# A change to a kernel

A Trainium2 kernel in raw Bass. Each change is traced through the code before it is run; then its result is given, and at the end why.

## The inputs

From the reference program:

~~~python
kernel_name = 'mk_perceiver_d4_seqx_r8_1b890d'
~~~

The reference program's inputs, by name, type and shape:

~~~text
x: float32 [1, 64, 128]
ctx_768: float32 [1, 6272, 96]
mask_BxS_bf1: bool [1, 64]
mask_BxS2_bf1: bool [1, 6272]
L0_xattn_Wq: float32 [128, 128]
L0_xattn_bq: float32 [128]
L0_xattn_Wk: float32 [96, 128]
L0_xattn_bk: float32 [128]
L0_xattn_Wv: float32 [96, 128]
L0_xattn_bv: float32 [128]
L0_xattn_Wo: float32 [128, 128]
L0_xattn_bo: float32 [128]
L0_xattn_ln_gamma: float32 [128]
L0_xattn_ln_beta: float32 [128]
L0_attn_ln0_g: float32 [128]
L0_attn_ln0_b: float32 [128]
L0_attn_ln1_g: float32 [128]
L0_attn_ln1_b: float32 [128]
L0_attn_time_decay: float32 [128]
L0_attn_time_first: float32 [128]
L0_attn_tm_k: float32 [128]
L0_attn_tm_v: float32 [128]
L0_attn_tm_r: float32 [128]
L0_attn_Wk: float32 [128, 128]
L0_attn_Wv: float32 [128, 128]
L0_attn_Wr: float32 [128, 128]
L0_attn_Wo: float32 [128, 128]
L0_attn_cm_k: float32 [128]
L0_attn_cm_r: float32 [128]
L0_attn_Wck: float32 [128, 512]
L0_attn_Wcv: float32 [512, 128]
L0_attn_Wcr: float32 [128, 128]
L0_ffn_w_router: float32 [128, 8]
L0_ffn_w1: float32 [8, 128, 512]
L0_ffn_b1: float32 [8, 512]
L0_ffn_w2: float32 [8, 512, 128]
L0_ffn_b2: float32 [8, 128]
L1_xattn_Wq: float32 [128, 128]
L1_xattn_bq: float32 [128]
L1_xattn_Wk: float32 [128, 96]
L1_xattn_bk: float32 [128]
L1_xattn_Wv: float32 [128, 96]
L1_xattn_bv: float32 [128]
L1_xattn_Wo: float32 [128, 128]
L1_xattn_bo: float32 [128]
L1_attn_w_qkv: float32 [128, 192]
L1_attn_w_o: float32 [128, 128]
L1_ffn_clip_x: float32 [1]
L1_ffn_clip_down: float32 [1]
L1_ffn_w_gate: float32 [352, 128]
L1_ffn_w_up: float32 [352, 128]
L1_ffn_w_down: float32 [128, 352]
L2_xattn_Wq: float32 [128, 128]
L2_xattn_Wk: float32 [96, 128]
L2_xattn_Wv: float32 [96, 128]
L2_xattn_W_film_in: float32 [128, 256]
L2_xattn_b_film_in: float32 [256]
L2_xattn_W_film_out: float32 [128, 256]
L2_xattn_b_film_out: float32 [256]
L2_xattn_g_norm_in: float32 [128]
L2_xattn_b_norm_in: float32 [128]
L2_xattn_g_norm_out: float32 [128]
L2_xattn_b_norm_out: float32 [128]
L2_xattn_g_ffn: float32 [128]
L2_xattn_b_ffn: float32 [128]
L2_xattn_W1: float32 [128, 512]
L2_xattn_b1: float32 [512]
L2_xattn_W2: float32 [512, 128]
L2_xattn_b2: float32 [128]
L2_xattn_log_dt: float32 [128]
L2_xattn_A_re: float32 [128, 64]
L2_xattn_A_im: float32 [128, 64]
L2_xattn_C_re: float32 [128, 64]
L2_xattn_C_im: float32 [128, 64]
L2_xattn_D_skip: float32 [128]
L2_xattn_mod_gate: float32 []
L2_attn_w_q: float32 [128, 128]
L2_attn_b_q: float32 [128]
L2_attn_w_k: float32 [128, 128]
L2_attn_b_k: float32 [128]
L2_attn_w_v: float32 [128, 128]
L2_attn_b_v: float32 [128]
L2_attn_w_o: float32 [128, 128]
L2_attn_b_o: float32 [128]
L2_ffn_in_proj_w: float32 [384, 128]
L2_ffn_in_proj_b: float32 [384]
L2_ffn_out_proj_w: float32 [128, 128]
L2_ffn_out_proj_b: float32 [128]
L2_ffn_ln1_g: float32 [128]
L2_ffn_ln1_b: float32 [128]
L2_ffn_ln2_g: float32 [128]
L2_ffn_ln2_b: float32 [128]
L2_ffn_w_group: float32 [128, 4]
L2_ffn_b_group: float32 [4]
L2_ffn_w_expert: float32 [4, 128, 2]
L2_ffn_b_expert: float32 [4, 2]
L2_ffn_w1: float32 [8, 128, 256]
L2_ffn_b1: float32 [8, 256]
L2_ffn_w2: float32 [8, 256, 128]
L2_ffn_b2: float32 [8, 128]
L3_xattn_Wq: float32 [128, 128]
L3_xattn_bq: float32 [128]
L3_xattn_Wkv: float32 [256, 96]
L3_xattn_bkv: float32 [256]
L3_xattn_Wo: float32 [128, 128]
L3_xattn_bo: float32 [128]
L3_attn_w_dec_attn: float32 [128, 128]
L3_attn_w_out: float32 [128, 256]
L3_attn_b_out: float32 [128]
L3_ffn_Wfc_s: float32 [128, 512]
L3_ffn_bfc_s: float32 [512]
L3_ffn_Wproj_s: float32 [512, 128]
L3_ffn_bproj_s: float32 [128]
L3_ffn_Wr: float32 [128, 8]
L3_ffn_Wfc: float32 [8, 128, 512]
L3_ffn_bfc: float32 [8, 512]
L3_ffn_Wproj: float32 [8, 512, 128]
L3_ffn_bproj: float32 [8, 128]
~~~

## The kernel

This version passes the check below. Parts that the changes do not touch are left out, as marked.

~~~python
from contextlib import ExitStack
from itertools import count, islice
import concourse.bass as bass
from concourse import mybir
import numpy as np
F32 = mybir.dt.float32
BF16 = mybir.dt.bfloat16
F16 = mybir.dt.float16
I32 = mybir.dt.int32
U8 = mybir.dt.uint8
ACT = mybir.ActivationFunctionType
ALU = mybir.AluOpType
AX_X = mybir.AxisListType.X
T = 64
C = 128
H = 16
DH = C // H
G = 4
HG = H // G
KEYS = 6272
CTX = 96
KT_TILES = KEYS // 128
CHUNK = 512
CHUNKS = -(-KEYS // CHUNK)
SUPER = 896
SUPERS = KEYS // SUPER
TPS = SUPER // 128
HALF = SUPER // 2
E = 8
# ... lines 30 to 35 left out
LN_EPS = 1e-5
SCALE = DH ** -0.5
# ... lines 38 to 43 stand in the diff
EARLY1 = [4, 2, 4, 2, 0]
EARLY3 = [2, 1, 1, 0, 4, 0, 2, 2, 2]
MAX_SUPERS = [3, 2, 2]
BIAS_ROW = 4096.0
QUERY_GAIN = 2.0 ** 9
# ... lines 49 to 90 left out
SMALL = ["consts", "l0x", "l0a", "l0f", "l1x", "l1a", "l1f", "l2x", "l2a", "l2f", "l3x", "l3a", "l3f"]
def width(pack):
    return sum(cols for _, _, cols in PACKS[pack])
def column(pack, name):
    at = 0
    for n, rows, cols in PACKS[pack]:
# ... lines 97 to 102 left out
        self.sem, self.base, self.order, self.sent = sem, 0, [], 0
    def stage(self, *names):
        assert self.sent == len(self.order), self.order[self.sent:]
        self.base += len(self.order)
        self.order, self.sent = list(names), 0
    def mark(self, name):
        assert self.order[self.sent] == name, (self.order[self.sent], name)
        self.sent += 1
        return self.sem, 1
    def at(self, name):
        return self.sem, self.base + self.order.index(name) + 1
class Chain:
    def __init__(self, engine, sem):
        self.engine, self.sem, self.n = engine, sem, 0
    def __call__(self, ins):
        self.n += 1
        ins.then_inc(self.sem, 1)
        self.engine.wait_ge(self.sem, self.n)
def spread(ap, axis, shape):
    return ap.unsqueeze(axis).to_broadcast(shape)
class Memory:
    def __init__(self, nc, ctx, dram):
        self.nc, self.ctx, self.dram = nc, ctx, dram
        def sb(name, shape, dt=F32):
            return ctx.enter_context(nc.sbuf_tensor(name, shape, dt))
        self.sem = lambda name: ctx.enter_context(nc.semaphore(name))
        self.homes = {}
        self.psum = ctx.enter_context(nc.psum_tensor("psum", [128, 8, 512], F32))
        self.x = sb("x", [T, C])
        self.wide = sb("wide", [128, 2 * KEYS])
        self.ctx_t = sb("ctx_t", [CTX + 2, KEYS])
        self.ring = sb("ring", [128, KT_TILES * CTX])
        self.values = sb("values", [128, KT_TILES * TILE_VALUES + 32 - PAIR])
        self.value_pairs = self.values[:, 0:KT_TILES * TILE_VALUES].rearrange("p (n r) -> p n r", r=PAIR)
        self.experts = sb("experts", [128, width("experts3")])
        self.ctx_top = sb("ctx_top", [CTX + 1, SUPERS + 1])
        self.rows = sb("rows", [T, width("rows")])
        self.packs = {}
# ... lines 141 to 150 left out
        self.ones = sb("ones", [128, 128])
        self.kernel_reversed = sb("kernel_reversed", [C, T])
        self.xn = sb("xn", [T, C])
        self.stats = sb("stats", [T, 6])
# ... lines 155 to 161 stand in the diff
        self.pool_done = Events(self.sem("pool_done"))
        self.ones_row = self.sem("ones_row")
# ... lines 164 to 169 left out
    def w(self, pack, name):
        at, rows, cols = column(pack, name)
        return self.packs[pack][0:rows, at:at + cols]
    def row(self, name):
        at, _, cols = column("rows", name)
        return self.rows[:, at:at + cols]
# ... lines 176 to 179 left out
def dve_moments(mem, source, event, slot=0):
    nc, step = mem.nc, mem.dve_step
# ... lines 182 to 188 left out
def dve_normalised(mem, out, source, when):
    mem.nc.vector.wait_ge(*mem.pool_done.at(when))
    return mem.nc.vector.tensor_scalar(out, source, mem.moments[:, 0:1], mem.rstd[:, 1:2],
                                       ALU.subtract, ALU.mult)
def load_context(mem, sp):
# ... lines 194 to 201 stand in the diff
    pool.memset(mem.value_pairs[:, :, 2 * DH:PAIR], 1.0).then_inc(event, 1)
class EarlyValues:
    def __init__(self, mem, pack):
        self.mem, self.pack = mem, pack
        self.projected, self.copied = mem.sem(f"{pack}_early_projected"), mem.sem(f"{pack}_early_copied")
        self.units_projected = self.units_copied = 0
    def tiles(self, unit):
        first = unit // 2 * TPS + unit % 2 * 4
        tiles = range(first, first + (3 if unit % 2 else 4))
        return tiles, self.mem.psum[:, 5 + unit % 2, 0:len(tiles) * C]
    def pe(self, pe, count):
        for unit in range(self.units_projected, self.units_projected + count):
# ... lines 214 to 220 stand in the diff
                last = self.mem.nc.tensor.matmul(
                    bank[:, i * C:(i + 1) * C], self.mem.ctx_t[0:CTX + 1, t * 128:(t + 1) * 128],
# ... lines 223 to 225 left out
    def act(self, act, count):
        for unit in range(self.units_copied, self.units_copied + count):
            tiles, bank = self.tiles(unit)
            act.wait_ge(self.projected, unit + 1)
            self.mem.nc.scalar.activation(
                self.mem.value_pairs[:, tiles[0] * PAIRS:(tiles[-1] + 1) * PAIRS, 0:2 * DH],
                bank.rearrange("p (n r) -> p n r", r=2 * DH), ACT.Identity).then_inc(self.copied, 1)
        self.units_copied += count
def load_pack(mem, sp, pack):
    sp.dma_start(mem.packs[pack][:, :], mem.dram[pack]).then_inc(mem.loaded[pack], 16)
def load_later(mem, sp):
    for pack in ["l0a", "l0f"]:
        load_pack(mem, sp, pack)
    sp.dma_start(mem.experts[:, 0:width("experts0")], mem.dram["experts0"]).then_inc(mem.loaded["experts0"], 16)
    for pack in ["l1x", "l1a", "l1f", "l3f"]:
        load_pack(mem, sp, pack)
def stage_load(mem):
    nc, dram = mem.nc, mem.dram
    constants_set = mem.sem("constants_set")
    with nc.Block(no_gpsimd_drain=True) as block:
# ... lines 246 to 252 stand in the diff
                .then_inc(mem.loaded["rows_first"], 16)
            load_context(mem, sp)
        @block.vector
# ... lines 256 to 262 stand in the diff
    step = mem.dve_step
    pack = "l0x"
    ps = mem.psum
    ident = mem.w("consts", "ident")
    four_heads = mem.w("consts", "four_heads")
    NUMERATOR_BANK, DEN_BANK, Y_BANK, O_BANK = 1, 2, 0, 3
    RING, PROBS = 2, 4
    HALVES = 2 * SUPERS
# ... lines 271 to 291 stand in the diff
    parts_of_keys = mem.experts[:, 0:KEYS].bitcast(F16).rearrange("p (u n k) -> p u n k", u=SUPERS, n=2)
    probs = mem.ring[:, 0:PROBS * H * T].rearrange("p (b n) -> p b n", b=PROBS)
# ... lines 294 to 296 left out
    with ExitStack() as local:
        def sb(name, shape, dt=F32):
            return local.enter_context(nc.sbuf_tensor(f"{pack}_{name}", shape, dt))
        keys_abs = sb("keys_abs", [CTX + 1, C])
        key_gain, exp_gain = sb("key_gain", [C, 1]), sb("exp_gain", [C, 1])
        bound, power, inverse = sb("bound", [C, 1]), sb("power", [C, 1]), sb("inverse", [C, 1])
        zeros16 = sb("zeros16", [1, 4 * T], BF16)
        xnT = sb("xnT", [C, T])
        QT = sb("QT", [C, T])
        Qbd = sb("Qbd", [C, HG, T])
        Q_high, Q_low = sb("Q_high", [C, HG * T], F16), sb("Q_low", [C, HG * T], F16)
        Q_stack = sb("Q_stack", [C, G, HG * T], F16)
        OT = sb("OT", [C, 2, T])
        weighed, rden = sb("weighed", [C, 2, 2, T]), sb("rden", [C, 2, T])
        residual = sb("residual", [T, C])
# ... lines 312 to 317 stand in the diff
            @block.sync
            def _(sp):
                sp.dma_start(mem.packs["consts"][:, CONSTS_FIRST:], mem.dram["consts"][:, CONSTS_FIRST:])\
                    .then_inc(mem.loaded["consts"], 16)
# ... lines 322 to 336 stand in the diff
            def _(pe):
                def keys(n):
                    if n >= 2:
                        pe.wait_ge(low_ready, n - 1)
                        pe.wait_ge(squares_ready, n - 1)
                    nc.tensor.matmul(ps[:, 1 + n % 2, 0:HALF], mem.w(pack, "Wk"),
                                     mem.ctx_t[0:CTX + 1, n * HALF:(n + 1) * HALF], start=True, stop=True)\
                        .then_inc(keys_projected, 1)
                def values(u):
                    if u >= 2:
                        pe.wait_ge(values_copied, u - 1)
                    for j in range(TPS):
                        key = u * SUPER + j * 128
                        last = nc.tensor.matmul(ps[:, 4 + 2 * (u % 2) + j // 4, (j % 4) * C:(j % 4 + 1) * C],
                                                mem.ctx_t[0:CTX + 1, key:key + 128], mem.w(pack, "Wv"),
                                                start=True, stop=True)
                    last.then_inc(values_projected, 1)
# ... lines 354 to 402 stand in the diff
                        last = nc.tensor.matmul(ps[:, 4 + pair + g // 2, (g % 2) * 256:(g % 2 + 1) * 256],
                                                stack[0:STACK, u, g, j * 128:(j + 1) * 128],
                                                Q_stack[0:STACK, g, :], start=True, stop=True)
                    last.then_inc(scores_ready, 1)
                def weigh(t):
                    pe.wait_ge(probs_ready, t + 1)
                    for pair in range(PAIRS):
                        quarter, half, at = pair % 4, pair // 4, t * TILE_VALUES + pair * PAIR
                        last = nc.tensor.matmul(
                            ps[32 * quarter:32 * quarter + 32, O_BANK, 128 * half:128 * half + 128],
                            mem.values[:, at:at + 32], probs[:, t % PROBS, 2 * T * pair:2 * T * (pair + 1)],
                            start=False, stop=t == KT_TILES - 1 and half == 1)
                    last.then_inc(pv_done, 1)
# ... lines 416 to 425 stand in the diff
                for t in range(0, KT_TILES, 2):
                    pair = range(t, min(t + 2, KT_TILES))
# ... lines 428 to 434 stand in the diff
                pe.wait_ge(*dve_done.at("weighed"))
                for a in range(2):
                    nc.tensor.matmul(ps[:, DEN_BANK, 0:2 * T], own_sum[:, a, :], weighed[:, a, :, :],
                                     start=a == 0, stop=a == 1)
                for a in range(2):
# ... lines 440 to 445 stand in the diff
                                            stop=b == 1)
                last.then_inc(*pe_done.mark("projected"))
            @block.scalar
            def _(act):
                def square(n):
                    u, half = n // 2, slice((n % 2) * HALF, (n % 2 + 1) * HALF)
# ... lines 452 to 456 left out
                def high(n):
                    u, half = n // 2, slice((n % 2) * HALF, (n % 2 + 1) * HALF)
                    nc.scalar.activation(parts_of_keys[:, u, 0, half], ps[:, 1 + n % 2, 0:HALF], ACT.Identity,
                                         scale=key_gain[:, :]).then_inc(high_ready, 1)
                def copy_values(u):
                    bank = 4 + 2 * (u % 2)
                    act.wait_ge(values_projected, u + 1)
                    nc.scalar.activation(mem.value_pairs[:, u * TPS * PAIRS:(u + 1) * TPS * PAIRS, 0:2 * DH],
# ... lines 465 to 483 stand in the diff
                        act.wait_ge(scales_ready, u + 1)
# ... lines 485 to 490 left out
                    if j in (3, 5) and u + AHEAD < SUPERS:
# ... lines 492 to 507 stand in the diff
            @block.vector
            def _(dve):
                v = nc.vector
                def high(n):
                    u, half = n // 2, slice((n % 2) * HALF, (n % 2 + 1) * HALF)
                    dve.wait_ge(squares_ready, n + 1)
                    v.tensor_scalar(parts_of_keys[:, u, 0, half], ps[:, 1 + n % 2, 0:HALF], key_gain[:, :], None,
                                    ALU.mult).then_inc(high_ready, 1)
                def low(n):
                    u, half = n // 2, slice((n % 2) * HALF, (n % 2 + 1) * HALF)
                    dve.wait_ge(high_ready, n + 1)
# ... lines 519 to 528 stand in the diff
                                    ALU.mult).then_inc(scales_ready, 1)
                def context_top(piece):
                    dve.wait_ge(mem.loaded[f"ctx{piece}"], 16)
                    for u in range(*CTX_PIECES[piece]):
                        ins = v.tensor_reduce(mem.ctx_top[:, u:u + 1], mem.ctx_t[0:CTX + 1, u * SUPER:(u + 1) * SUPER],
                                              AX_X, ALU.max, apply_absolute_value=True)
                    return ins
# ... lines 536 to 538 left out
                dve.wait_ge(mem.loaded[pack], 16)
# ... lines 540 to 607 stand in the diff
                    .then_inc(*dve_done.mark("weighed"))
# ... lines 609 to 621 left out
def stage_long_attention(mem, level):
    nc = mem.nc
    pe_done, act_done, dve_done, pool_done = mem.pe_done, mem.act_done, mem.dve_done, mem.pool_done
    step = mem.dve_step
    pack = f"l{level}x"
    ps = mem.psum
    ident = mem.w("consts", "ident")
    four_heads = mem.w("consts", "four_heads")
# ... lines 630 to 632 left out
    HALVES = 2 * SUPERS
    STACK = 98
    BATCHES = [(0, 2), (2, 4), (4, 6), (6, 7)]
    PER_BATCH = 13
    N_CHUNKS = len(MAX_SUPERS)
# ... lines 638 to 640 left out
    first = [(n, s) for n in range(2 * MAX_SUPERS[0]) for s in range(2)]
# ... lines 642 to 659 left out
    def sem(name):
        return mem.sem(f"{pack}_{name}")
    keys_projected, high_ready, low_ready = sem("keys_projected"), sem("high_ready"), sem("low_ready")
    stacked = [sem(f"stacked{b}") for b in range(len(BATCHES))]
# ... lines 664 to 671 left out
    def stacked_with(u):
        return stacked[next(b for b, (lo, hi) in enumerate(BATCHES) if lo <= u < hi)], 16 * PER_BATCH
# ... lines 674 to 677 left out
    stack = mem.wide[:, :].bitcast(F16).rearrange("p (u g k) -> p u g k", u=SUPERS, g=G)
    parts_of_keys = mem.experts[:, 0:KEYS].bitcast(F16).rearrange("p (u n k) -> p u n k", u=SUPERS, n=2)
# ... lines 680 to 686 left out
    with ExitStack() as local:
        def sb(name, shape, dt=F32):
            return local.enter_context(nc.sbuf_tensor(f"{pack}_{name}", shape, dt))
        key_gain, query_gain = sb("key_gain", [C, 1]), sb("query_gain", [C, 1])
        exp_gain, gain = sb("exp_gain", [C, 1]), sb("gain", [C, 1])
        power, inverse = sb("power", [C, 1]), sb("inverse", [C, 1])
        q_top, q_top1 = sb("q_top", [C, 1]), sb("q_top1", [1, 1])
        spare = mem.experts[:, KEYS:KEYS + 12 * T]
        keys_abs = spare[0:CTX + 1, 10 * T:12 * T]
        xnT, QT = spare[:, 0:T], spare[:, T:2 * T]
        Qbd = spare[:, 2 * T:6 * T].rearrange("p (h t) -> p h t", t=T)
        Q_high, Q_low = spare[:, 6 * T:8 * T].bitcast(F16), spare[:, 8 * T:10 * T].bitcast(F16)
        Q_stack = sb("Q_stack", [STACK, N_CHUNKS, G, HG * T], F16)
# ... lines 700 to 709 left out
        weighed, rden = sb("weighed", [C, 2, 2, T]), sb("rden", [C, 2, T])
        residual = sb("residual", [T, C])
        with nc.Block(no_gpsimd_drain=True) as block:
            @block.sync
            def _(sp):
                for b, (lo, hi) in enumerate(BATCHES):
                    sp.wait_ge(high_ready, 2 * hi)
                    sp.wait_ge(low_ready, 2 * hi)
                    for g in range(G):
                        for block_row, part in enumerate([0, 1, 0]):
                            sp.dma_start(stack[32 * block_row:32 * block_row + 32, lo:hi, g, :],
                                         parts_of_keys[32 * g:32 * g + 32, lo:hi, part, :]).then_inc(stacked[b], 16)
                    sp.dma_start(stack[96:98, lo:hi, :, :], mem.dram["bias_rows"][:, lo:hi, :, :])\
                        .then_inc(stacked[b], 16)
# ... lines 724 to 769 left out
                nc.tensor.transpose(ps[0:C, 0, 0:T], mem.xn[:, :], ident[0:T, 0:T]).then_inc(*pe_done.mark("xnT"))
                project_more(1)
                pe.wait_ge(*dve_done.at("xnT"))
                nc.tensor.matmul(ps[0:C, 0, 256:320], mem.w(pack, "Wq"), xnT[:, :], start=True, stop=True)\
# ... lines 774 to 909 left out
            def _(pool):
                pool_rstd(mem, "var", "rstd")
# ... lines 912 to 953 left out
                v.tensor_copy(xnT[:, :], ps[0:C, 0, 0:T]).then_inc(*dve_done.mark("xnT"))
# ... lines 955 to 1076 left out
                    v.tensor_copy(gathered, last_sums).then_inc(*dve_done.mark("weighed"))
# ... lines 1078 to 1085 left out
def stage_rwkv(mem):
    nc = mem.nc
    pe_done, act_done, dve_done, pool_done = mem.pe_done, mem.act_done, mem.dve_done, mem.pool_done
    step = mem.dve_step
    ps = mem.psum
    ident = mem.w("consts", "ident")
# ... lines 1092 to 1096 left out
    def w(name):
        return mem.w("l0a", name)
    with ExitStack() as local:
        def sb(name, shape, dt=F32):
            return local.enter_context(nc.sbuf_tensor("l0a_" + name, shape, dt))
# ... lines 1102 to 1170 left out
            def _(pool):
                pool_rstd(mem, "var", "rstd")
                pool_rstd(mem, "a_var", "a_rstd")
                pool_rstd(mem, "c_var", "c_rstd")
# ... lines 1175 to 1251 left out
        self.mem, self.name, self.n, self.chunks, self.function = mem, name, experts, hidden // C, function
# ... lines 1253 to 1265 left out
        lo, hi = b * self.per_bank, min(self.n, (b + 1) * self.per_bank)
# ... lines 1267 to 1279 left out
        mem, nc = self.mem, self.mem.nc
# ... lines 1281 to 1286 left out
        mem, nc, w = self.mem, self.mem.nc, self.chunks
# ... lines 1288 to 1311 left out
        mem, v = self.mem, self.mem.nc.vector
# ... lines 1313 to 1326 left out
        mem, v, ch = self.mem, self.mem.nc.vector, self.chunks
# ... lines 1328 to 1339 left out
        mem = self.mem
# ... lines 1341 to 1343 left out
    v, step = mem.nc.vector, mem.dve_step
# ... lines 1345 to 1352 left out
    v, step = mem.nc.vector, mem.dve_step
# ... lines 1354 to 1357 left out
def stage_topk_experts(mem, level):
    nc = mem.nc
    pe_done, act_done, dve_done, pool_done = mem.pe_done, mem.act_done, mem.dve_done, mem.pool_done
    step = mem.dve_step
    name = f"l{level}f"
    n_experts = E + (level == 3)
    ps = mem.psum
# ... lines 1365 to 1371 left out
    with ExitStack() as local:
        def sb(label, shape, dt=F32):
            return local.enter_context(nc.sbuf_tensor(f"{name}_{label}", shape, dt))
        experts = Experts(mem, sb, name, n_experts, HID, ACT.Gelu_apprx_tanh, (w1, w2))
        xnT = sb("xnT", [C, T])
        scores, top, total = sb("scores", [T, E]), sb("top", [T, 1]), sb("total", [T, 1])
        padded, work, best, mask = sb("padded", [T, 16]), sb("work", [T, 16]), sb("best", [T, 8]), sb("mask", [T, E])
# ... lines 1379 to 1393 left out
            def _(act):
                act.wait_ge(*dve_done.at("scores"))
                nc.scalar.activation(padded[:, 0:E], scores[:, :], ACT.Exp).then_inc(*act_done.mark("exp"))
                experts.act_hidden(act)
            @block.gpsimd
            def _(pool):
                pool_rstd(mem, "var", "rstd")
# ... lines 1401 to 1407 left out
                v.tensor_copy(xnT[:, :], ps[0:C, 0, 0:T]).then_inc(*dve_done.mark("xnT"))
# ... lines 1409 to 1433 left out
        self.mem, self.mask = mem, mask
        self.QT, self.KT, self.V = sb("QT", [C, T]), sb("KT", [C, T]), sb("V", [T, C])
        at = iter(range(self.RING, mem.ring.shape[1], HG * T))
# ... lines 1437 to 1439 left out
        self.Qbd, self.weighted, self.S, self.P = ring(1), ring(1), ring(2), ring(2)
# ... lines 1441 to 1444 left out
        nc, mem, ps = self.mem.nc, self.mem, self.mem.psum
# ... lines 1446 to 1467 left out
        mem = self.mem
# ... lines 1469 to 1471 left out
        mem, shape = self.mem, [C, HG, T]
# ... lines 1473 to 1476 left out
        mem, v, step, ps = self.mem, self.mem.nc.vector, self.mem.dve_step, self.mem.psum
# ... lines 1478 to 1503 left out
    pe_done, act_done, dve_done, pool_done = mem.pe_done, mem.act_done, mem.dve_done, mem.pool_done
    step, ps = mem.dve_step, mem.psum
    ident = mem.w("consts", "ident")
# ... lines 1507 to 1515 left out
        xnT = sb("xnT", [C, T])
        qkv = sb("qkv", [T, (QK + G) * DH])
        squares, unit = sb("squares", [T, QK, DH]), sb("unit", [T, QK, DH])
        sums, norms, half = sb("sums", [T, QK]), sb("norms", [T, QK]), sb("half", [T, QK])
# ... lines 1520 to 1523 left out
            def _(sp):
                sp.wait_ge(mem.mask_row, 1)
                sp.dma_start(mem.ctx_t[CTX + 1:CTX + 2, :].rearrange("o (n k) -> o n k", n=KT_TILES), mem.mask_bias[:, :])\
                    .then_inc(mem.loaded["mask"], 16)
# ... lines 1528 to 1530 left out
                nc.tensor.transpose(ps[0:C, 0, 0:T], mem.xn[:, :], ident[0:T, 0:T]).then_inc(*pe_done.mark("xnT"))
# ... lines 1532 to 1544 left out
            def _(act):
                heads.act(act)
            @block.gpsimd
            def _(pool):
                pool_rstd(mem, "var", "rstd")
                pool_power(mem, norms[:, :], sums[:, :], half[:, :], dve_done.at("squares"), "norms")
# ... lines 1551 to 1560 left out
                v.tensor_copy(xnT[:, :], ps[0:C, 0, 0:T]).then_inc(*dve_done.mark("xnT"))
# ... lines 1562 to 1565 left out
                v.tensor_reduce(sums[:, :], squares[:, :, :], AX_X, ALU.add).then_inc(*dve_done.mark("squares"))
# ... lines 1567 to 1591 left out
    pe_done, act_done, dve_done, pool_done = mem.pe_done, mem.act_done, mem.dve_done, mem.pool_done
    step, ps = mem.dve_step, mem.psum
    ident = mem.w("consts", "ident")
# ... lines 1595 to 1655 left out
            def _(act):
                act.wait_ge(mem.loaded["l1f"], 16)
                at, _, _ = column("l1f", "clip_x")
                nc.scalar.activation(clips[:, :], mem.packs["l1f"][:, at:at + 2], ACT.Exp, scale=-1.0)\
                    .then_inc(*act_done.mark("clips"))
                act.wait_ge(*pe_done.at("gate_up"))
                nc.scalar.activation(silu[:, :], ps[0:T, 5, 0:FFQ], ACT.Silu).then_inc(*act_done.mark("silu"))
            @block.gpsimd
            def _(pool):
                pool_rstd(mem, "var", "rstd")
# ... lines 1666 to 1729 left out
    pe_done, act_done, dve_done, pool_done = mem.pe_done, mem.act_done, mem.dve_done, mem.pool_done
    step, ps = mem.dve_step, mem.psum
# ... lines 1732 to 1737 left out
    def w(name):
        return mem.w("l2a", name)
# ... lines 1740 to 1747 left out
            def _(sp):
                sp.dma_start(mem.experts[:, 0:width("experts2")], mem.dram["experts2"])\
                    .then_inc(mem.loaded["experts2"], 16)
# ... lines 1751 to 1766 left out
            def _(act):
                heads.act(act)
                early.act(act, sum(EARLY3[0:4]))
            @block.gpsimd
            def _(pool):
                pool_rstd(mem, "var", "rstd")
                pool_value_ones(mem, mem.value_ones)
                pool.wait_ge(mem.value_ones, 2)
# ... lines 1775 to 1806 left out
    def w(name):
        return mem.w("l2f", name)
# ... lines 1809 to 1852 left out
            def _(act):
                heads.act(act)
                early.act(act, sum(EARLY3[4:8]))
                act.wait_ge(*dve_done.at("scores"))
                nc.scalar.activation(exps[:, :], scores[:, :], ACT.Exp).then_inc(*act_done.mark("gate_exps"))
                early.act(act, EARLY3[8])
                experts.act_hidden(act)
            @block.gpsimd
            def _(pool):
                pool_rstd(mem, "var", "rstd")
                pool_rstd(mem, "mid_var", "mid_rstd")
                pool_rstd(mem, "out_var", "out_rstd")
# ... lines 1865 to 1967 left out
            def _(act):
                act.wait_ge(*dve_done.at("less_max"))
                nc.scalar.activation(P[:, :], S[:, :], ACT.Exp, accum_out=total[:, :])\
                    .then_inc(*act_done.mark("exps"))
                act.wait_ge(*dve_done.at("out"))
                nc.scalar.activation(out[:, :], out[:, :], ACT.Tanh).then_inc(*act_done.mark("tanh"))
            @block.gpsimd
            def _(pool):
                pool_rstd(mem, "var", "rstd")
# ... lines 1977 to 2033 left out
        def w(name):
            return mem.w("l2x", name)
# ... lines 2036 to 2154 left out
    def w(name):
        return mem.w("l2x", name)
# ... lines 2157 to 2187 left out
            def _(sp):
                for name in ["l2a", "l2f", "l3a"]:
                    load_pack(mem, sp, name)
                sp.dma_start(token8[:, :], mem.dram["token_mask"].to_broadcast([C, T])).then_inc(masks_loaded, 16)
                sp.dma_start(ctx_tiles, mem.dram["ctx_tiles"]).then_inc(tiles_loaded, 16)
                sp.wait_ge(tiles_loaded, 16)
# ... lines 2194 to 2293 left out
            def _(pool):
                pool_rstd(mem, "var", "rstd")
                pool_rstd(mem, "a_var", "a_rstd")
                state_kernel.pool(pool)
                pool_rstd(mem, "x_mid_var", "h_rstd")
                pool_rstd(mem, "out_var", "out_rstd")
# ... lines 2300 to 2411 left out
        def _(sp):
            sp.dma_start(mem.dram["out"], mem.x[:, :]).then_inc(stored, 16)
            sp.wait_ge(stored, 16)
            for pack in SMALL:
                sp.wait_ge(mem.loaded[pack], 16)
# ... lines 2417 to 2568 left out
~~~

## The check

Each version is built for the chip and then run in the instruction-level simulator with its race detector on. The run must end, and the outputs must be finite and agree with the reference within bounds. A version can fail by a data race, a semaphore race, a deadlock, NaN or inf, wrong values, a read of memory that it has not written, or a refusal by the build. The simulator fills memory that was never written with NaN and refuses most reads of bytes that still belong to an earlier tile. The race detector takes semaphore waits and drains, with what follows from them, as order. Queue order serves between TensorE's matmuls and transposes, except in the row-tile case below; on another engine it does not order a compute instruction's write after an earlier compute instruction's read, whatever the distance. It also counts as data races, when nothing orders them, two engines on one PSUM bank and 32-partition quadrant, reads included; two matmuls from different row tiles of one tiling mode into one bank and quadrant; and two Pool instructions in which different Q7 cores both read or both write the same 16 partitions, the cores being counted from each operand's start partition. A wait on an engine's compute instruction covers its earlier compute instructions. Most reads of SBUF or PSUM bytes last written under another tensor's name are refused, padding included.

## Change 1, to the kernel above

~~~diff
--- before.py
+++ after.py
@@ -38,6 +38,7 @@
 LOWEST = -3.0e38
 CTX_PIECES = [(0, 2), (2, 4), (4, 6), (6, 7)]
 CONSTS_FIRST = 128 + HG
+WARMING = 5
 PAIRS = H // 2
 PAIR = 2 * DH + 1
 TILE_VALUES = PAIRS * PAIR
@@ -155,7 +156,7 @@
         self.moments = sb("moments", [T, 2])
         self.rstd = sb("rstd", [T, 2])
         self.loaded = {p: self.sem("loaded_" + p) for p in
-                       SMALL + ["x", "consts_first", "rows_first", "ctx0", "ctx1", "ctx2", "ctx3", "mask", "rows", "experts0", "experts2", "experts3"]}
+                       SMALL + ["x", "consts_first", "rows_first", "l0x_rest", "ctx0", "ctx1", "ctx2", "ctx3", "mask", "rows", "experts0", "experts2", "experts3"]}
         self.pe_done = Events(self.sem("pe_done"))
         self.act_done = Events(self.sem("act_done"))
         self.dve_done = Events(self.sem("dve_done"))
@@ -194,8 +195,12 @@
     for n, (lo, hi) in enumerate(CTX_PIECES):
         piece = slice(lo * SUPER, hi * SUPER)
         sp.dma_start(mem.ctx_t[0:CTX, piece], mem.dram["ctx_t"][:, piece]).then_inc(mem.loaded[f"ctx{n}"], 16)
-def pool_ones_row(mem):
-    mem.nc.gpsimd.memset(mem.ctx_t[CTX:CTX + 1, :], 1.0).then_inc(mem.ones_row, 1)
+def ones_row(mem, engine, half):
+    engine.memset(mem.ctx_t[CTX:CTX + 1, half * KEYS // 2:(half + 1) * KEYS // 2], 1.0).then_inc(mem.ones_row, 1)
+def warm(mem, pe, count):
+    for _ in range(count):
+        mem.nc.tensor.matmul(mem.psum[:, 2, 0:512], mem.ones[:, :], spread(mem.ones[:, :], 1, [128, 4, 128]),
+                             start=True, stop=True)
 def pool_value_ones(mem, event):
     pool = mem.nc.gpsimd
     mem.pool_step(pool.memset(mem.values[:, KT_TILES * TILE_VALUES:], 0.0))
@@ -214,7 +219,7 @@
             tiles, bank = self.tiles(unit)
             if unit == 0:
                 pe.wait_ge(self.mem.loaded[self.pack], 16)
-                pe.wait_ge(self.mem.ones_row, 1)
+                pe.wait_ge(self.mem.ones_row, 2)
             if unit >= 2:
                 pe.wait_ge(self.copied, unit - 1)
             for i, t in enumerate(tiles):
@@ -246,7 +251,7 @@
         @block.sync
         def _(sp):
             sp.dma_start(mem.x[:, :], dram["x"]).then_inc(mem.loaded["x"], 16)
-            load_pack(mem, sp, "l0x")
+            sp.dma_start(mem.packs["l0x"][:, 0:3 * C], dram["l0x"][:, 0:3 * C]).then_inc(mem.loaded["l0x"], 16)
             sp.dma_start(mem.packs["consts"][:, 0:CONSTS_FIRST], dram["consts"][:, 0:CONSTS_FIRST])\
                 .then_inc(mem.loaded["consts_first"], 16)
             sp.dma_start(mem.rows[:, 0:C], dram["rows"][:, 0:C].to_broadcast([T, C]))\
@@ -256,7 +261,16 @@
         def _(dve):
             nc.vector.memset(mem.ones[:, :], 1.0).then_inc(constants_set, 1)
             nc.vector.memset(mem.minus_half[:, :], -0.5).then_inc(constants_set, 1)
+            ones_row(mem, nc.vector, 0)
             dve.wait_ge(constants_set, 2)
+            dve.wait_ge(mem.ones_row, 1)
+        @block.gpsimd
+        def _(pool):
+            ones_row(mem, nc.gpsimd, 1)
+        @block.tensor
+        def _(pe):
+            pe.wait_ge(constants_set, 1)
+            warm(mem, pe, WARMING)
 def stage_first_attention(mem):
     nc = mem.nc
     pe_done, act_done, dve_done, pool_done = mem.pe_done, mem.act_done, mem.dve_done, mem.pool_done
@@ -271,21 +285,27 @@
     STACK = 96
     PARTS = 12
     AHEAD = 3
-    act_done.stage()
+    BATCHES = [(0, 1), (1, 3), (3, 5), (5, 7)]
+    blocks = [(g, block_row) for g in range(G) for block_row in range(3)]
+    OF_SCALAR = [(g, 2) for g in range(G)]
+    OF_SYNC = [[block for block in blocks if b or block not in OF_SCALAR] for b in range(len(BATCHES))]
+    act_done.stage("Q_stack")
     pe_done.stage("xnT", "Qp", "QT", "key_bound", "own", "projected")
-    dve_done.stage("var", "xn", "xnT", "q_sum", "Qn", "QT", "bounds", "key_gain", "Q_stack", "weighed",
+    dve_done.stage("var", "xn", "xnT", "q_sum", "Qn", "QT", "Q_parts", "bounds", "key_gain", "weighed",
                    "OT", "out_var", "x")
     pool_done.stage("rstd", "q_rsqrt", "out_rstd")
     def sem(name):
         return mem.sem(f"{pack}_{name}")
     keys_projected, high_ready, low_ready = sem("keys_projected"), sem("high_ready"), sem("low_ready")
-    stacked = [sem(f"stacked{u}") for u in range(SUPERS)]
+    stacked = [sem(f"stacked{b}") for b in range(len(BATCHES))]
+    rows_ready, turned = sem("rows_ready"), sem("turned")
+    def stacked_with(u):
+        return stacked[next(b for b, (lo, hi) in enumerate(BATCHES) if lo <= u < hi)], 16 * PARTS
     values_projected, values_copied = sem("values_projected"), sem("values_copied")
     scores_ready, probs_ready = sem("scores_ready"), sem("probs_ready")
     pv_done = sem("pv_done")
     squares_ready, norms_ready = sem("squares_ready"), sem("norms_ready")
-    key_sums_ready, key_rsqrt_ready, scales_ready = (
-        sem("key_sums_ready"), sem("key_rsqrt_ready"), sem("scales_ready"))
+    key_rsqrt_ready, scales_ready = sem("key_rsqrt_ready"), sem("scales_ready")
     def tiles_of(u):
         return slice(u * TPS, (u + 1) * TPS)
     stack = mem.wide[:, :].bitcast(F16).rearrange("p (u g k) -> p u g k", u=SUPERS, g=G)
@@ -312,6 +332,7 @@
         Qp, Qn, sq = sb("Qp", [T, C]), sb("Qn", [T, C]), sb("sq", [T, C])
         q_sum, q_rsqrt = sb("q_sum", [T, 1]), sb("q_rsqrt", [T, 1])
         squares = mem.experts[:, KEYS:KEYS + 2 * SUPER].rearrange("p (n k) -> p n k", n=2)
+        norm_rows = mem.experts[0:64, KEYS + 2 * SUPER:KEYS + 2 * SUPER + 512]
         key_sums, key_scale = sb("key_sums", [128, KT_TILES]), sb("key_scale", [128, KT_TILES])
         z, zn = sb("z", [T, C]), sb("zn", [T, C])
         with nc.Block(no_gpsimd_drain=True) as block:
@@ -322,15 +343,35 @@
                 sp.dma_start(mem.rows[:, C:], mem.dram["rows"][:, C:].to_broadcast([T, width("rows") - C]))\
                     .then_inc(mem.loaded["rows"], 16)
                 sp.dma_start(mem.mask8[:, :], mem.dram["context_mask"]).then_inc(mem.loaded["mask"], 16)
-                for u in range(SUPERS):
-                    sp.wait_ge(high_ready, 2 * u + 2)
-                    sp.wait_ge(low_ready, 2 * u + 2)
-                    for g in range(G):
-                        for block_row, part in enumerate([0, 1, 0]):
-                            sp.dma_start(stack[32 * block_row:32 * block_row + 32, u, g, :],
-                                         parts_of_keys[32 * g:32 * g + 32, u, part, :]).then_inc(stacked[u], 16)
+                sp.dma_start(mem.packs["l0x"][:, 3 * C:], mem.dram["l0x"][:, 3 * C:])\
+                    .then_inc(mem.loaded["l0x_rest"], 16)
+                def turn_norms(u):
+                    sp.wait_ge(rows_ready, u + 1)
+                    for quarter, first, tiles in [(0, 0, 4), (1, 4, 3)]:
+                        sp.dma_start(key_sums[:, u * TPS + first:u * TPS + first + tiles],
+                                     norm_rows[32 * quarter:32 * quarter + 1, 0:128 * tiles]
+                                     .rearrange("o (t p) -> o p t", t=tiles)).then_inc(turned, 16)
+                def stack_keys(b):
+                    lo, hi = BATCHES[b]
+                    sp.wait_ge(high_ready, 2 * hi)
+                    sp.wait_ge(low_ready, 2 * hi)
+                    for g, block_row in OF_SYNC[b]:
+                        sp.dma_start(stack[32 * block_row:32 * block_row + 32, lo:hi, g, :],
+                                     parts_of_keys[32 * g:32 * g + 32, lo:hi, block_row % 2, :]).then_inc(stacked[b], 16)
+                turn_norms(0)
+                stack_keys(0)
+                turn_norms(1)
+                stack_keys(1)
+                turn_norms(2)
+                turn_norms(3)
+                stack_keys(2)
+                turn_norms(4)
+                turn_norms(5)
+                stack_keys(3)
+                turn_norms(6)
                 for semaphore in stacked:
                     sp.wait_ge(semaphore, 16 * PARTS)
+                sp.wait_ge(turned, 32 * SUPERS)
                 sp.wait_ge(norms_ready, SUPERS)
                 load_later(mem, sp)
             @block.tensor
@@ -354,49 +395,51 @@
                 def norms(u):
                     pe.wait_ge(squares_ready, 2 * u + 2)
                     if u:
-                        pe.wait_ge(key_sums_ready, u)
-                    for j in range(TPS):
-                        t = u * TPS + j
-                        last = nc.tensor.matmul(ps[:, 0, 384 + t:385 + t], squares[:, u % 2, j * 128:(j + 1) * 128],
-                                                mem.ones[:, 0:1], start=True, stop=True)
+                        pe.wait_ge(rows_ready, u)
+                    for quarter, first, tiles in [(0, 0, 4), (1, 4, 3)]:
+                        last = nc.tensor.matmul(ps[32 * quarter:32 * quarter + 32, 0, 0:128 * tiles], mem.ones[:, 0:32],
+                                                squares[:, u % 2, 128 * first:128 * (first + tiles)],
+                                                start=True, stop=True)
                     last.then_inc(norms_ready, 1)
+                warm(mem, pe, 2)
+                pe.wait_ge(mem.loaded["consts_first"], 16)
+                pe.wait_ge(*dve_done.at("xn"))
+                nc.tensor.transpose(ps[0:C, 3, 0:T], mem.xn[:, :], ident[0:T, 0:T]).then_inc(*pe_done.mark("xnT"))
                 pe.wait_ge(mem.loaded[pack], 16)
-                pe.wait_ge(mem.ones_row, 1)
+                pe.wait_ge(mem.ones_row, 2)
                 pe.wait_ge(mem.loaded["ctx0"], 16)
                 values(0)
-                pe.wait_ge(mem.loaded["consts_first"], 16)
-                pe.wait_ge(*dve_done.at("xn"))
-                nc.tensor.transpose(ps[0:C, 0, 0:T], mem.xn[:, :], ident[0:T, 0:T]).then_inc(*pe_done.mark("xnT"))
+                pe.wait_ge(*dve_done.at("xnT"))
+                nc.tensor.matmul(ps[0:T, 3, 192:320], xnT[:, :], mem.w(pack, "Wq"), start=True, stop=True)\
+                    .then_inc(*pe_done.mark("Qp"))
                 values(1)
-                pe.wait_ge(*dve_done.at("xnT"))
-                nc.tensor.matmul(ps[0:T, 0, 192:320], xnT[:, :], mem.w(pack, "Wq"), start=True, stop=True)\
-                    .then_inc(*pe_done.mark("Qp"))
                 pe.wait_ge(mem.loaded["ctx1"], 16)
                 values(2)
                 pe.wait_ge(*dve_done.at("Qn"))
-                nc.tensor.transpose(ps[0:C, 0, 320:384], Qn[:, :], ident[0:T, 0:T]).then_inc(*pe_done.mark("QT"))
-                values(3)
+                nc.tensor.transpose(ps[0:C, 3, 320:384], Qn[:, :], ident[0:T, 0:T]).then_inc(*pe_done.mark("QT"))
                 keys(0)
                 keys(1)
+                values(3)
+                norms(0)
                 pe.wait_ge(mem.loaded["ctx2"], 16)
                 values(4)
+                values(5)
                 pe.wait_ge(*dve_done.at("bounds"))
-                nc.tensor.matmul(ps[:, 0, 64:192], mem.ones[0:CTX + 1, :], keys_abs[:, :], start=True, stop=True)\
+                nc.tensor.matmul(ps[:, 3, 64:192], mem.ones[0:CTX + 1, :], keys_abs[:, :], start=True, stop=True)\
                     .then_inc(*pe_done.mark("key_bound"))
-                values(5)
                 pe.wait_ge(mem.loaded["ctx3"], 16)
                 values(6)
                 keys(2)
-                pe.wait_ge(*dve_done.at("key_gain"))
-                norms(0)
-                for n in range(3, 2 * AHEAD):
+                keys(3)
+                norms(1)
+                for n in range(4, 2 * AHEAD):
                     keys(n)
-                pe.wait_ge(*dve_done.at("Q_stack"))
+                pe.wait_ge(*act_done.at("Q_stack"))
                 pe.wait_ge(values_copied, SUPERS)
                 pe.wait_ge(mem.value_ones, 1)
                 def scores(t):
                     u, j, pair = t // TPS, t % TPS, 2 * (t % RING)
-                    pe.wait_ge(stacked[u], 16 * PARTS)
+                    pe.wait_ge(*stacked_with(u))
                     if t >= RING:
                         pe.wait_ge(probs_ready, t - RING + 1)
                     for g in range(G):
@@ -416,10 +459,11 @@
                 def prepare(t):
                     for tile in (t, t + 1):
                         u, j = tile // TPS, tile % TPS
-                        if j == 0 and u + 1 < SUPERS:
-                            norms(u + 1)
+                        if j == 0 and u + 2 < SUPERS:
+                            norms(u + 2)
                         if j in (2, 4) and u + AHEAD < SUPERS:
                             keys(2 * (u + AHEAD) + j // 4)
+                pe.wait_ge(*dve_done.at("key_gain"))
                 nc.tensor.matmul(ps[:, O_BANK, 0:4 * T], zeros16[:, 0:128], zeros16[:, :], start=True, stop=False)
                 scores(0)
                 scores(1)
@@ -428,7 +472,8 @@
                     for tile in pair:
                         if tile + 2 < KT_TILES:
                             scores(tile + 2)
-                    prepare(t)
+                        if tile == t:
+                            prepare(t)
                     for tile in pair:
                         weigh(tile)
                 pe.wait_ge(mem.loaded["consts"], 16)
@@ -440,6 +485,7 @@
                     last = nc.tensor.matmul(ps[:, NUMERATOR_BANK, 0:2 * T], own_head[:, a, :], weighed[:, a, :, :],
                                             start=a == 0, stop=a == 1)
                 last.then_inc(*pe_done.mark("own"))
+                pe.wait_ge(mem.loaded["l0x_rest"], 16)
                 pe.wait_ge(*dve_done.at("OT"))
                 for b in range(2):
                     last = nc.tensor.matmul(ps[0:T, Y_BANK, 0:C], OT[:, b, :], wo_halves[:, b, :], start=b == 0,
@@ -465,19 +511,29 @@
                                          ps[:, bank:bank + 2, :].rearrange("p b n -> p (b n)")[:, 0:SUPER]
                                          .rearrange("p (n r) -> p n r", r=2 * DH), ACT.Identity)\
                         .then_inc(values_copied, 1)
-                for u in range(4):
+                for u in range(3):
                     copy_values(u)
                 square(0)
                 square(1)
+                copy_values(3)
+                act.wait_ge(*dve_done.at("Q_parts"))
+                for g in range(G):
+                    for block_row, part in enumerate([Q_high, Q_high, Q_low]):
+                        ins = nc.scalar.activation(Q_stack[32 * block_row:32 * block_row + 32, g, :],
+                                                   part[32 * g:32 * g + 32, :], ACT.Identity)
+                ins.then_inc(*act_done.mark("Q_stack"))
                 copy_values(4)
                 act.wait_ge(*dve_done.at("key_gain"))
                 high(0)
                 high(1)
                 copy_values(5)
+                act.wait_ge(low_ready, 2)
+                for g, block_row in OF_SCALAR:
+                    act.dma_start(stack[32 * block_row:32 * block_row + 32, 0:1, g, :],
+                                  parts_of_keys[32 * g:32 * g + 32, 0:1, 0, :]).then_inc(stacked[0], 16)
                 copy_values(6)
                 for n in range(2, 2 * AHEAD):
                     square(n)
-                    high(n)
                 for t in range(KT_TILES):
                     u, j, pair = t // TPS, t % TPS, 2 * (t % RING)
                     if j == 0:
@@ -492,16 +548,15 @@
                         square(2 * (u + AHEAD) + j // 4)
             @block.gpsimd
             def _(pool):
-                pool_ones_row(mem)
+                pool.wait_ge(mem.ones_row, 2)
                 pool_rstd(mem, "var", "rstd")
-                pool.wait_ge(mem.ones_row, 1)
                 pool.wait_ge(*pool_done.at("rstd"))
                 pool_value_ones(mem, mem.value_ones)
                 pool.wait_ge(mem.value_ones, 1)
                 pool_power(mem, q_rsqrt[:, :], q_sum[:, :], mem.minus_half[0:T, 0:1],
                            dve_done.at("q_sum"), "q_rsqrt")
                 for u in range(SUPERS):
-                    pool.wait_ge(key_sums_ready, u + 1)
+                    pool.wait_ge(turned, 32 * (u + 1))
                     nc.gpsimd.tensor_tensor(key_scale[:, tiles_of(u)], key_sums[:, tiles_of(u)],
                                             mem.minus_half[:, tiles_of(u)], ALU.pow).then_inc(key_rsqrt_ready, 1)
                 pool_rstd(mem, "out_var", "out_rstd")
@@ -519,10 +574,13 @@
                     v.scalar_tensor_tensor(out=parts_of_keys[:, u, 1, half], in0=ps[:, 1 + n % 2, 0:HALF],
                                            scalar=key_gain[:, :], in1=parts_of_keys[:, u, 0, half],
                                            op0=ALU.mult, op1=ALU.subtract).then_inc(low_ready, 1)
-                def take_key_sums(u):
+                def take_norms(u):
                     dve.wait_ge(norms_ready, u + 1)
-                    v.tensor_scalar(key_sums[:, tiles_of(u)], ps[:, 0, 384:384 + KT_TILES][:, tiles_of(u)],
-                                    1e-24, None, ALU.max).then_inc(key_sums_ready, 1)
+                    if u:
+                        dve.wait_ge(turned, 32 * u)
+                    v.tensor_scalar(norm_rows[0:64, 0:384], ps[0:64, 0, 0:384], 1e-24, None, ALU.max)
+                    v.tensor_scalar(norm_rows[0:32, 384:512], ps[0:32, 0, 384:512], 1e-24, None, ALU.max)\
+                        .then_inc(rows_ready, 1)
                 def scale_keys(u):
                     dve.wait_ge(key_rsqrt_ready, u + 1)
                     v.tensor_scalar(key_scale[:, tiles_of(u)], key_scale[:, tiles_of(u)], exp_gain[:, :], None,
@@ -540,68 +598,65 @@
                 step(v.tensor_scalar(keys_abs[:, :].bitcast(I32), mem.w(pack, "Wk").bitcast(I32), MAGNITUDE_BITS,
                                      None, ALU.bitwise_and))
                 dve_normalised(mem, mem.xn[:, :], mem.x[:, :], "rstd").then_inc(*dve_done.mark("xn"))
-                dve.wait_ge(mem.ones_row, 1)
+                dve.wait_ge(mem.ones_row, 2)
+                dve.wait_ge(*pe_done.at("xnT"))
+                v.tensor_copy(xnT[:, :], ps[0:C, 3, 0:T]).then_inc(*dve_done.mark("xnT"))
                 context_top(0)
-                dve.wait_ge(*pe_done.at("xnT"))
-                v.tensor_copy(xnT[:, :], ps[0:C, 0, 0:T]).then_inc(*dve_done.mark("xnT"))
                 dve.wait_ge(mem.loaded["rows_first"], 16)
                 dve.wait_ge(*pe_done.at("Qp"))
-                step(v.tensor_tensor(Qp[:, :], ps[0:T, 0, 192:320], mem.row("l0x_bq"), ALU.add))
+                step(v.tensor_tensor(Qp[:, :], ps[0:T, 3, 192:320], mem.row("l0x_bq"), ALU.add))
                 step(v.tensor_tensor(sq[:, :], Qp[:, :], Qp[:, :], ALU.mult))
                 step(v.tensor_reduce(q_sum[:, :], sq[:, :], AX_X, ALU.add))
                 v.tensor_scalar(q_sum[:, :], q_sum[:, :], 1e-24, None, ALU.max)\
                     .then_inc(*dve_done.mark("q_sum"))
-                context_top(1)
                 dve.wait_ge(*pool_done.at("q_rsqrt"))
                 v.tensor_scalar(Qn[:, :], Qp[:, :], q_rsqrt[:, :], None, ALU.mult)\
                     .then_inc(*dve_done.mark("Qn"))
+                context_top(1)
+                dve.wait_ge(*pe_done.at("QT"))
+                v.tensor_scalar(QT[:, :], ps[0:C, 3, 320:384], SCALE * QUERY_GAIN, None, ALU.mult)\
+                    .then_inc(*dve_done.mark("QT"))
+                dve.wait_ge(mem.loaded["consts_first"], 16)
+                dve.wait_ge(*dve_done.at("QT"))
+                step(v.tensor_tensor(Qbd[:, :, :], spread(QT[:, :], 1, [C, HG, T]),
+                                     spread(four_heads, 2, [C, HG, T]), ALU.mult))
+                whole = Qbd[:, :, :].rearrange("p h t -> p (h t)")
+                step(v.tensor_copy(Q_high[:, :], whole))
+                v.tensor_tensor(Q_low[:, :], whole, Q_high[:, :], ALU.subtract).then_inc(*dve_done.mark("Q_parts"))
                 context_top(2)
-                dve.wait_ge(*pe_done.at("QT"))
-                v.tensor_scalar(QT[:, :], ps[0:C, 0, 320:384], SCALE * QUERY_GAIN, None, ALU.mult)\
-                    .then_inc(*dve_done.mark("QT"))
                 step(context_top(3))
                 step(v.tensor_reduce(mem.ctx_top[:, SUPERS:SUPERS + 1], mem.ctx_top[:, 0:SUPERS], AX_X, ALU.max))
                 v.tensor_scalar(keys_abs[:, :], keys_abs[:, :], mem.ctx_top[:, SUPERS:SUPERS + 1], None, ALU.mult)\
                     .then_inc(*dve_done.mark("bounds"))
-                dve.wait_ge(mem.loaded["consts_first"], 16)
-                dve.wait_ge(*dve_done.at("QT"))
-                step(v.tensor_tensor(Qbd[:, :, :], spread(QT[:, :], 1, [C, HG, T]),
-                                     spread(four_heads, 2, [C, HG, T]), ALU.mult))
+                take_norms(0)
                 dve.wait_ge(*pe_done.at("key_bound"))
-                step(v.tensor_reduce(bound[:, :], ps[:, 0, 64:192], AX_X, ALU.max))
+                step(v.tensor_reduce(bound[:, :], ps[:, 3, 64:192], AX_X, ALU.max))
                 step(v.tensor_scalar(power[:, :], bound[:, :], 1e-30, None, ALU.max))
                 bits = power[:, :].bitcast(I32)
                 step(v.tensor_scalar(bits, bits, EXPONENT_BITS, None, ALU.bitwise_and))
                 step(v.reciprocal(inverse[:, :], power[:, :]))
                 v.tensor_scalar(key_gain[:, :], inverse[:, :], 2.0 ** 13, None, ALU.mult)\
                     .then_inc(*dve_done.mark("key_gain"))
-                whole = Qbd[:, :, :].rearrange("p h t -> p (h t)")
-                step(v.tensor_copy(Q_high[:, :], whole))
                 dve.wait_ge(*dve_done.at("key_gain"))
                 low(0)
                 low(1)
-                step(v.tensor_tensor(Q_low[:, :], whole, Q_high[:, :], ALU.subtract))
-                v.tensor_scalar(exp_gain[:, :], power[:, :], 2.0 ** -13 / QUERY_GAIN, None, ALU.mult)
-                for g in range(G):
-                    for block_row, part in enumerate([Q_high, Q_high, Q_low]):
-                        ins = v.tensor_copy(Q_stack[32 * block_row:32 * block_row + 32, g, :],
-                                            part[32 * g:32 * g + 32, :])
-                ins.then_inc(*dve_done.mark("Q_stack"))
-                dve.wait_ge(*dve_done.at("Q_stack"))
-                low(2)
-                take_key_sums(0)
-                low(3)
-                scale_keys(0)
-                for n in range(4, 2 * AHEAD):
+                step(v.tensor_scalar(exp_gain[:, :], power[:, :], 2.0 ** -13 / QUERY_GAIN, None, ALU.mult))
+                for n in range(2, 2 * AHEAD):
+                    high(n)
                     low(n)
+                    if n == 2:
+                        scale_keys(0)
+                    if n == 3:
+                        take_norms(1)
+                scale_keys(1)
                 dve.wait_ge(mem.loaded["rows"], 16)
                 step(v.tensor_tensor(residual[:, :], Qp[:, :], mem.row("l0x_bo"), ALU.add))
-                for u in range(1, SUPERS):
-                    take_key_sums(u)
-                    scale_keys(u)
-                    for n in range(2 * (u + AHEAD - 1), min(2 * (u + AHEAD), HALVES)):
+                for u in range(2, SUPERS):
+                    take_norms(u)
+                    for n in range(2 * (u + AHEAD - 2), min(2 * (u + AHEAD - 1), HALVES)):
                         high(n)
                         low(n)
+                    scale_keys(u)
                 dve.wait_ge(pv_done, KT_TILES)
                 v.tensor_copy(weighed[:, :, :, :].rearrange("p a b q -> p b a q"),
                               ps[:, O_BANK, 0:4 * T].rearrange("p (b a q) -> p b a q", b=2, a=2))\
~~~

### Trace

1. Hunks in order.
   - `WARMING = 5`. A new semaphore `l0x_rest`.
   - `ones_row` splits row 96 of `ctx_t` in two (columns 0:3136 and 3136:6272), each memset adding 1 to `mem.ones_row`. `warm` writes PSUM bank 2.
   - `EarlyValues.pe` waits for 2.
   - The l0x load is cut at column 3*C.
   - `stage_load`: Vector memsets half 0 and waits `ones_row` >= 1, Pool memsets half 1, PE warms.
   - First attention: `BATCHES`, four `stacked` semaphores, `rows_ready`, `turned`. Mark "Q_stack" goes to Scalar, "Q_parts" is new. `norm_rows` takes `experts` columns 8064:8576.
   - Sync: `turn_norms` and `stack_keys`.
   - PE: norms as rows in bank 0, the query pieces moved to bank 3, reordered.
   - Scalar: builds `Q_stack`, issues 4 stacking DMAs, drops `high(2..5)`.
   - Pool: waits `turned`.
   - Vector: `take_norms`, reordered, high from n = 2.

2. `stage_load`, Vector: `memset(mem.ones)`, `memset(mem.minus_half)`, `ones_row(mem, nc.vector, 0)`, then `dve.wait_ge(constants_set, 2)` and `dve.wait_ge(mem.ones_row, 1)`. Pool: `ones_row(mem, nc.gpsimd, 1)` with no wait before it. So `mem.ones_row` gets two increments, one from each engine. Which one meets the wait for 1? If Vector's memset ends first, its own does. If Pool's ends first, Pool's does, and Vector passes while its own half-row may still be in flight. The Trainium skill's architecture overview says that engines have their own instruction streams and meet only through semaphores. The wait on `constants_set` concerns Vector's own earlier memsets and says nothing of Pool. So no line orders the two increments, and the wait at 1 can be met by either. That is the case "a wait that different increments can meet".

3. Is this cured by the later waits for 2? `pool.wait_ge(mem.ones_row, 2)`, `pe.wait_ge(mem.ones_row, 2)` and `dve.wait_ge(mem.ones_row, 2)` need both increments, so they are unambiguous and the data of the row are safe for their readers. They do not remove the wait at 1, which stands in the first block. The old code had one memset and one increment, so its waits at 1 had a single source.

4. Other shared counts. `constants_set` >= 1 on PE: both increments come from Vector, in its FIFO order, so the first is `ones`, which `warm` reads. `high_ready`: Scalar gives 1 and 2, Vector gives 3 onward. `low(0)` waits 1 and `low(1)` waits 2 before `high(2)` issues, so each value has one source. `stacked[0]`: Sync sends 8 and Scalar 4, and every wait is for 16*12 = 192, all of them. No partial count there.

5. `turned`: two DMAs per u add 32. Could the DMAs of u+1 fill the count for u? `turn_norms(u+1)` waits `rows_ready` u+2, which needs `take_norms(u+1)`, which waits `turned` 32*(u+1). So they cannot be in flight together. The same wait protects `norm_rows` from being overwritten while DMA reads it. The increment on the second `tensor_scalar` covers the first.

6. PSUM. `warm` writes bank 2, later written by `keys(1)`, both on PE. Bank 3 carries xnT, Qp, QT and key_bound; each PE write waits for Vector's read of the preceding one ("xnT", "Qn", "bounds"). The opening O_BANK matmul stands after `pe.wait_ge(*dve_done.at("key_gain"))`, which follows the `bound` reduction. Bank 0: `norms(u)` waits `rows_ready` u, so Vector's read is over. The two norm matmuls use quadrants 0 and 1 with all 128 rows; the second's start clears only quadrant 1. `take_norms` reads 0:64 by 0:384 and 0:32 by 384:512, both written.

7. Deadlock at the start. PE `keys(0)`, `keys(1)`, `values(3)`; Scalar copies 0 to 2, squares 0 and 1, copies 3. `values(5)` needs 4 copies, and has them. `key_bound` needs "bounds", which Vector reaches before `take_norms(0)`. Scalar's Q_stack needs "Q_parts", after QT only. `keys(2)` waits `low_ready` 1, after key_gain. `norms(1)` waits squares 4 and `rows_ready` 1. Vector's n == 3 then gives `rows_ready` 2, so `turn_norms(1)` passes and `stack_keys(1)` waits for 6. All advance.

8. Middle and end. Tile 7: `norms(3)` needs squares of n = 6, 7, whose keys issued at tiles 2 and 4. Batch (3,5) needs `high_ready` 10, from keys 8, 9 at tiles 9 and 11; it is first read by tile 21. `turn_norms(5)` needs `norms(5)` at tile 21. Batch (5,7) needs 14, from keys at tiles 23 and 25, and is read from tile 35. `prepare(48)` includes tile 49, where u = 7 and nothing runs. No cycle appears.

9. Operands. The `Q_stack` activations start at partitions 0, 32 or 64 and read from 32g, all quadrant starts. Wo is waited on through `l0x_rest`. The layout of l0x and the width of `experts` are in left-out lines, so the two column splits cannot be confirmed. `load_later` overwrites `experts` only after `turned`, `norms_ready` and all stacks.

10. Weighing. The rest traces as ordered and live. The one fault met is Vector's `wait_ge(mem.ones_row, 1)` in the first block, with two unordered incrementers. It is independent of data and comes before the other risks. The forecast is a semaphore race, reported in `stage_load`.

Verdict before the run: it fails with a semaphore race (chance of passing: 12 in 100).

### Result

The version was refused by the build.

~~~text
ValueError: Your last dimension for experts ap.ap=[[9216, 1], [1, 128], [128, 4]] isn't contiguous! This results in O(n) DMAs for 1 element each. Fix or silence with `dma_start(..., allow_slow_non_contiguous=True)` or `with nc.allow_non_contiguous_dma(reason=...)`, which add [1, 1] padding
  line 2480, in first_cross_attention: stage_first_attention(mem)
  line 339, in stage_first_attention: @block.sync
  line 361, in _: turn_norms(0)
  line 351, in turn_norms: sp.dma_start(key_sums[:, u * TPS + first:u * TPS + first + tiles],
~~~

## Trying a fix

The message refuses the source of `turn_norms(0)`'s first DMA. `norm_rows` holds tile t's sums at columns 128*t + p of one row, so `"o (t p) -> o p t"` gives the pattern [9216, 1], [1, 128], [128, 4]: its last dimension steps 128 elements, one element per run. The change's new `turn_norms` set it off; the other DMA there, with 3 tiles, has the same slip. A repair can store the tiles of one key position adjacently, so that the last step is 1. Vector already copies these sums out of PSUM and can permute them in that copy; silencing the DMA would keep the slow pattern. Writing each quarter separately keeps the two outputs on disjoint partitions. The refusal also hid step 2's fault: Vector's wait for `mem.ones_row` at 1 has two unordered incrementers, so it becomes 2.

~~~diff
--- before.py
+++ after.py
@@ -264,5 +264,5 @@
             ones_row(mem, nc.vector, 0)
             dve.wait_ge(constants_set, 2)
-            dve.wait_ge(mem.ones_row, 1)
+            dve.wait_ge(mem.ones_row, 2)
         @block.gpsimd
         def _(pool):
@@ -351,5 +351,5 @@
                         sp.dma_start(key_sums[:, u * TPS + first:u * TPS + first + tiles],
                                      norm_rows[32 * quarter:32 * quarter + 1, 0:128 * tiles]
-                                     .rearrange("o (t p) -> o p t", t=tiles)).then_inc(turned, 16)
+                                     .rearrange("o (p t) -> o p t", t=tiles)).then_inc(turned, 16)
                 def stack_keys(b):
                     lo, hi = BATCHES[b]
@@ -579,7 +579,10 @@
                     if u:
                         dve.wait_ge(turned, 32 * u)
-                    v.tensor_scalar(norm_rows[0:64, 0:384], ps[0:64, 0, 0:384], 1e-24, None, ALU.max)
-                    v.tensor_scalar(norm_rows[0:32, 384:512], ps[0:32, 0, 384:512], 1e-24, None, ALU.max)\
-                        .then_inc(rows_ready, 1)
+                    for quarter, tiles in [(0, 4), (1, 3)]:
+                        rows = slice(32 * quarter, 32 * quarter + 32)
+                        last = v.tensor_scalar(norm_rows[rows, 0:128 * tiles].rearrange("p (k t) -> p t k", t=tiles),
+                                               ps[rows, 0, 0:128 * tiles].rearrange("p (t k) -> p t k", t=tiles),
+                                               1e-24, None, ALU.max)
+                    last.then_inc(rows_ready, 1)
                 def scale_keys(u):
                     dve.wait_ge(key_rsqrt_ready, u + 1)
~~~

The source now steps 4 or 3 elements per key position and 1 within it, matching the columns of `key_sums`, and Vector writes in that same order. The instruction count and `rows_ready` are unchanged, and the second write's increment covers the first. Waiting for both row memsets cannot block, since Pool's has no wait before it. What remains is the left-out column order of l0x and any fault in the long reordered schedule that the refusal hid. Chance of passing: 73 in 100.

The patched version passed the check.

The run confirms the patched version as a whole, which was not run on a chip. The `"o (p t) -> o p t"` source with Vector's permuted writes cures the refusal and keeps the norms as rows. The `ones_row` hunk was never run alone, so that race is not proven. It makes Vector wait in `stage_load` for Pool's half-row too. By the printed lines, deleting the wait would do as well, since the later waits are for 2.

## Why change 1 failed

The deciding rule comes from the build itself: in raw Bass, a DMA whose last dimension is not contiguous is refused unless this is explicitly allowed. The Trainium skill's page on DMA bandwidth and descriptors gives the cost behind it, one descriptor per element. Before the change the key norms needed no DMA: the matmuls left each tile's sums as a PSUM column across the partitions, and Vector copied them straight into `key_sums`.

On a chip. The build refuses this version, so no program exists and nothing reaches a chip.

The trace in hindsight. Step 9 ("Operands.") missed the fault. It checked the partition starts of the Scalar copies but never wrote out the access pattern of the new DMA source. Step 5 visited `turn_norms` only for its semaphore counts, and the legality of the rearrangement was assumed.

Steps 2, 3 and 10 named a semaphore race at `dve.wait_ge(mem.ones_row, 1)`. The reasoning is sound on the printed code, since Vector's and Pool's increments are unordered and either can meet the wait. It is likely a real second fault, but no run showed it: the build stopped the first version, and the patched version already waits for 2. Step 10 ranked it as met first, although a build refusal precedes any simulation, and its statement that this wait is "the one fault met" passed over the DMA source.

The recounted batch, tile and semaphore numbers in steps 4 to 8 hold.

To carry over. When a change adds or alters a DMA, write out the step and count pairs of its source and destination and check that the last dimension steps 1, or that the build is explicitly told to allow the other form, before tracing any semaphore. A fault at build time outranks a race that only a run could show.
